# A change to a kernel

A Trainium2 kernel in raw Bass. Each change is traced through the code before it is run; then its result is given, and at the end why.

## The inputs

From the reference program:

~~~python
kernel_name = 'mk_hybrid_d1_jaxref_r4_37da21'
~~~

The reference program's inputs, by name, type and shape:

~~~text
L0_attn_a_x: float32 [2, 2048, 256]
L0_attn_a_Wqkv: float32 [256, 192]
L0_attn_a_Wout: float32 [64, 256]
L0_attn_a_bout: float32 [256]
L0_attn_b_Wq: float32 [256, 256]
L0_attn_b_bq: float32 [256]
L0_attn_b_Wk: float32 [256, 256]
L0_attn_b_bk: float32 [256]
L0_attn_b_Wv: float32 [256, 256]
L0_attn_b_bv: float32 [256]
L0_attn_b_Wo: float32 [256, 256]
L0_attn_b_bo: float32 [256]
L0_ffn_ln_gamma: float32 [256]
L0_ffn_ln_beta: float32 [256]
L0_ffn_abel_w: float32 [256, 256]
L0_ffn_abel_b: float32 [256]
L0_ffn_moe_gate_w: float32 [256, 8]
L0_ffn_moe_gate_b: float32 [8]
L0_ffn_ew1: float32 [8, 256, 512]
L0_ffn_eb1: float32 [8, 512]
L0_ffn_ew2: float32 [8, 512, 256]
L0_ffn_eb2: float32 [8, 256]
L0_ffn_gens: float32 [3, 256, 256]
L0_ffn_gc_w: float32 [512, 1]
L0_ffn_gc_b: float32 [1]
~~~

## The kernel

This version passes the check below. Parts that the changes do not touch are left out, as marked.

~~~python
from collections import namedtuple
from contextlib import ExitStack
import concourse.bass as bass
from concourse import mybir
F32, F32R, BF16, I32 = mybir.dt.float32, mybir.dt.float32r, mybir.dt.bfloat16, mybir.dt.int32
ACT, ALU, AX = mybir.ActivationFunctionType, mybir.AluOpType, mybir.AxisListType
P = 128
# ... lines 8 to 14 stand in the diff
    E, _, H = d["L0_ffn_ew1"].shape
    NROT = d["L0_ffn_gens"].shape[0]
    HEADS = 8
    DH = HD // HEADS
    T = B * N
    NT = T // P
    BT = N // P
    KC = C // P
    HC = H // P
    GT = BANK // P
    NG = NT // GT
    SLOTS = 2 * T // P + E - 1
    REGION = T + P
    CW = C + 2
    WORK = 7168
    ROUTE = 669
# ... lines 31 to 34 left out
    with ctx:
# ... lines 36 to 38 left out
        def sem(name):
            taken.append(nc.alloc_semaphore(name))
# ... lines 41 to 49 left out
        xs = sb("xs", [P, NT, C])
        rows = under("rows", [P, 2, 2, (KC + HC) * P], F32)
        queries = under("queries", [P, 3, 2, KC, BANK], F32)
        xh = sb("xh", [P, NT, CW])
        keys = under("keys", [P, BT // GT, 2, KC, BANK], F32)
        low2_in = under("low2_in", [P, E, HC, C], F32)
        ab = sb("ab", [P, NT, C])
# ... lines 57 to 59 left out
        abw = sb("abw", [P, KC, C + E])
# ... lines 61 to 73 left out
        ident = sb("ident", [P, P])
        identb = sb("identb", [P, P], BF16)
        causal = sb("causal", [P, P], BF16)
        tri = sb("tri", [P, P], BF16)
        onesb = sb("onesb", [P, P], BF16)
        onesf = sb("onesf", [1, P])
        mhalf = sb("mhalf", [P, 2 * GT])
        eidx = sb("eidx", [P, E])
        ebase = sb("ebase", [P, E])
        steps = sb("steps", [P, NT])
        sidx = sb("sidx", [P, SLOTS])
        zero = sb("zero", [P, CW])
        token = sb("token", [P, NT])
# ... lines 87 to 91 left out
        work = sb("work", [P, WORK])
        bank = ctx.enter_context(nc.psum_tensor("bank", [P, 8, BANK], F32))
# ... lines 94 to 98 left out
        xs_out = nc.dram_tensor("residual", (NG, P, GT * C), F32).ap()
        ab_out = nc.dram_tensor("dense", (NG, P, GT * C), F32).ap()
# ... lines 101 to 126 left out
        def cols(view, bc):
            return view.unsqueeze(len(view.shape)).to_broadcast(list(view.shape) + [bc])
# ... lines 129 to 147 left out
        def psum(b, n=1):
            return bank[:, b:b + n, :].rearrange("p a b -> p (a b)")
        def copy(eng, o, i, scale=1.0):
            return eng.activation(o, i, ACT.Copy, scale=scale)
        def raised(eng, o, i):
            return eng.activation(o, i, ACT.Copy, bias=1.0)
# ... lines 154 to 251 left out
                    def then(ins):
                        nonlocal n
                        n += 1
                        ins.then_inc(order, 1)
                        pool.wait_ge(order, n)
# ... lines 257 to 293 left out
                    def then(ins):
                        nonlocal n
                        n += 1
                        ins.then_inc(dve, 1)
                        v.wait_ge(dve, n)
# ... lines 299 to 507 left out
        def after(eng, semaphore, value):
            if not isinstance(value, int) or value >= 1:
                eng.wait_ge(semaphore, value)
# ... lines 511 to 537 left out
            def roots(self, pool, n, many=1):
                u = n % self.ring
                at = slice(u * 2 * GT, (u + many) * 2 * GT)
                pool.wait_ge(self.arg_ok, 2 * (n + many))
                pool.tensor_tensor(self.roots_[:, at], self.args[:, at], mhalf[:, 0:1].to_broadcast([P, many * 2 * GT]), ALU.pow).then_inc(self.root_ok, 1)
# ... lines 543 to 545 left out
            def count_one(self, ins):
                self.count += 1
                ins.then_inc(self.semaphore, 1)
            def settle(self, eng):
                eng.wait_ge(self.semaphore, self.count)
        qT = work[0:HD + 1, 0:T]
        route = Arena(work[:, WORK - ROUTE:WORK])
        zab = route.take(NT)
        oh = route.take(2 * NT, E, dt=BF16).rearrange("p (k t) e -> p k t e", k=2)
        dtop, wts = route.take(NT), route.take(NT, 2)
        slot = route.take(2, NT, dt=I32)
        either = route.take(2 * SLOTS)
        texp, trow = (either[:, q * SLOTS:(q + 1) * SLOTS].bitcast(I32) for q in range(2))
        texpf = route.take(SLOTS)
# ... lines 560 to 623 left out
                    def normalise(g):
                        u = g % 2
                        nrm.statistics(v, g, xs[:, g * GT:(g + 1) * GT, :])
                        v.wait_ge(nrm.root_ok, g + 1)
                        v.scalar_tensor_tensor(nb[u], nrm.sum[u], -0.5, nrm.root[u][:, 0, :], ALU.mult, ALU.mult
                                               ).then_inc(nb_ok, 1)
                        v.wait_ge(nb_ok, g + 1)
                        after(v, lnT_ps, g - 1)
                        for t in range(GT):
                            v.tensor_scalar(ln[u][:, t, :], xs[:, g * GT + t, :], nrm.root[u][:, 0, t:t + 1],
                                            nb[u][:, t:t + 1], ALU.mult, ALU.add).then_inc(ln_ok, 1)
# ... lines 635 to 664 left out
                    def turn(n):
                        act.wait_ge(fold_T, n + 1)
                        after(act, fold_Y, n - 1)
                        copy(act, ew2T[n % 2].rearrange("p c h -> p (c h)"), bank[:, 2, :]).then_inc(fold_TS, 1)
# ... lines 669 to 702 left out
                    def turn(n):
                        after(pe, fold_TS, n)
                        turn_half(pe, n, 2).then_inc(fold_T, 1)
# ... lines 706 to 748 left out
        def mixture(r):
# ... lines 750 to 782 left out
            RING = 4
# ... lines 784 to 821 left out
            spilled = [s(f"spilled{k}") for k in range(4)]
            BACK = 32 * NG // 4
            RETURNED = ((xs, xs_out), (ab, ab_out)) if r == 1 else ((xs, xs_out),)
# ... lines 825 to 830 stand in the diff
            PASS = ROUNDS * RING
            TURNS = (SLOTS - 1 - FIRST) // PASS
            HALF = GT // 2
            assert GT == 4
            TAIL = FIRST + TURNS * PASS
# ... lines 836 to 841 stand in the diff
            def over_tiles(eng, step=None, run=None):
                run = run or (lambda tiles: [step(*t) for t in tiles])
# ... lines 844 to 857 left out
            def normalise(v, g):
                u, q = g % 2, g % nrm.ring
                v.wait_ge(nrm.root_ok, g + 1 if r == 1 or g < 4 else 3 + g // 2)
                after(v, res_ok, GT * (g - 1))
                for k in range(2):
                    v.scalar_tensor_tensor(nb[u][:, k, :], nrm.sum[q], -0.5, nrm.root[q][:, k, :], ALU.mult, ALU.mult
                                           ).then_inc(nb_ok, 1)
# ... lines 865 to 915 stand in the diff
                    e, hs = half(FOLDS + n)
                    v.wait_ge(fold_ok, n + 1)
# ... lines 918 to 980 stand in the diff
                def copy_x(j, k, turn):
# ... lines 982 to 984 left out
                    v.scalar_tensor_tensor(f32r(q[:, 1]), bank[:, k % 2, 0:C], 1.0, q[:, 0], ALU.add, ALU.subtract).then_inc(xrT_ok, 1)
# ... lines 986 to 1032 left out
                def last_tile(g, k):
                    if 0 <= g < NG:
# ... lines 1035 to 1039 left out
                        src = (ab[:, g * GT + t, :], q[:, t, 0, 0:C], q[:, t, 1, 0:C])[k]
                        v.scalar_tensor_tensor(o, src, part, o, ALU.mult, ALU.add).then_inc(last_ok, 1)
                for g in range(NG + 2) if r == 1 else ():
                    u = g % 2
# ... lines 1044 to 1050 stand in the diff
                        small(v.scalar_tensor_tensor(z[u], z[u], gcb[:], zab[:, tiles(g)], ALU.add, ALU.add))
                        last_tile(g - 1, 1)
                        order.settle(v)
# ... lines 1054 to 1061 stand in the diff
                        for h in range(2):
                            whole(g - 2, h)
                    else:
                        for k in range(3):
                            last_tile(g - 1, k)
# ... lines 1067 to 1085 stand in the diff
                def fetch(j):
                    at = pool.value_load(trow[0:1, j:j + 1], min_val=0, max_val=E * REGION)
# ... lines 1088 to 1090 left out
                for j in range(SLOTS):
# ... lines 1092 to 1095 left out
                    pool.wait_ge(back_ok, past + j + 1)
# ... lines 1097 to 1111 stand in the diff
                        sp.dma_start(ew2[:, :, e, :], high2[e].rearrange("p (h c) -> p h c", h=HC)).then_inc(low_ld, 16)
                assert E == NG
                EARLY = 2
                def store_fold(n):
                    e, hs = half(FOLDS + n)
                    sp.wait_ge(rest_ok, n + 1)
# ... lines 1118 to 1130 stand in the diff
                for e in range(E):
# ... lines 1132 to 1153 left out
                if r == 0:
                    for k in range(4):
                        sp.wait_ge(spilled[k], BACK + 16 * NG // 4)
                y = yg[0:2 * T, :].rearrange("(t p k) c -> p t (k c)", p=P, k=2)
                for g in range(NG) if r == 1 else ():
                    after(sp, mix_ps, 2 * (g - RING + 1))
                    after(sp, last_ok, 3 * (g - RING + 1))
                    sp.dma_start(res[g % RING].rearrange("p t k c -> p t (k c)"), y[:, tiles(g), :]).then_inc(y_ld[g % RING][0], 16)
                if r == 1:
                    o = out.rearrange("b (n p) c -> p (b n) c", p=P)
                    for g in range(NG):
                        sp.wait_ge(x2_ok, 2 * (g + 1))
# ... lines 1166 to 1171 stand in the diff
                    after(act, fold_Y, n)
                    copy(act, late_T.rearrange("p c h -> p (c h)"), bank[:, 0, :]).then_inc(fold_TS, 1)
                def folded_late(n):
# ... lines 1175 to 1197 stand in the diff
                act.activation(dtop, dtop, ACT.Exp).then_inc(ed_ok, 1)
                act.wait_ge(bias_ps, 1)
                copy(act, bias.rearrange("p e c -> p (e c)"), psum(2, 4)).then_inc(bias_ok, 1)
# ... lines 1201 to 1203 left out
                def high_x(j, k):
                    act.wait_ge(xrT_ps, past + j + 1)
                    since(act, up_ps, j - 1)
                    raised(act, f32r(xrT[k % 2][:, 0]), bank[:, k % 2, 0:C]).then_inc(xhigh_ok, 1)
# ... lines 1208 to 1218 left out
                for g in range(NG) if r == 1 else ():
                    act.wait_ge(z_ok, g + 1)
                    act.activation(z[g % 2], z[g % 2], ACT.Exp, scale=-1.0).then_inc(ez_ok, 1)
                    act.wait_ge(gate_ok, 2 * (g + 1))
                    for t in range(BYP):
                        after(act, mix_ps, 2 * (g - 2) + t // HALF + 1)
                        parts = (gw2[g % 2][:, t, 0:1], gw2[g % 2][:, t, 1:2], shut[g % 2][:, t:t + 1])
                        for k, part in enumerate(parts):
# ... lines 1227 to 1239 stand in the diff
                    for t in range(GT):
                        last = pe.matmul(bank[:, t // 2, (t % 2) * C:(t % 2 + 1) * C],
                                         qT[:, (g * GT + t) * P:(g * GT + t + 1) * P], ctxm[:, g * B // NG, :],
                                         start=True, stop=True)
                    last.then_inc(att_ps, 1)
# ... lines 1245 to 1247 left out
                def fold_late(n):
# ... lines 1249 to 1300 stand in the diff
                    pe.wait_ge(turning_ld, 16)
# ... lines 1302 to 1304 left out
                pe.wait_ge(run_ok, NG)
                pe.wait_ge(lg_ok, NG)
                pe.matmul(bank[:, 6, 0:E], onesb[:], run[NG % 2], start=True, stop=True).then_inc(rank_ps, 1)
                pe.wait_ge(xT_ok, NG)
                pe.wait_ge(gelu_ok, NG)
# ... lines 1310 to 1385 left out
                for g in range(NG) if r == 1 else ():
                    for t in range(BYP):
# ... lines 1388 to 1391 left out
                        src = (res[g % RING][:, t, 0, 0:C], res[g % RING][:, t, 1, 0:C], ab[:, g * GT + t, :])
                        for k in range(3):
# ... lines 1394 to 1400 stand in the diff
            x.take(2, KC, BANK)
# ... lines 1402 to 1404 left out
# ... lines 1405 to 1410 stand in the diff
                ab_at.append(spare.take(GT, C))
            y_at = [y.rearrange("p t (k c) -> p t k c", k=2) for y in y_at]
            place = lambda g: g if g < 3 else 0
# ... lines 1414 to 1428 left out
# ... lines 1429 to 1434 stand in the diff
            assert KC * C == BANK and KC == 2
# ... lines 1436 to 1471 left out
            def vector(v):
# ... lines 1473 to 1509 left out
                def normalise(g):
                    u = g % 2
                    v.wait_ge(nrm.root_ok, g + 1)
                    v.scalar_tensor_tensor(nb, nrm.sum[u], -0.5, nrm.root[u][:, 0, :], ALU.mult, ALU.mult).then_inc(nb_ok, 1)
                    v.wait_ge(nb_ok, g + 1)
                    after(v, lnT_ps, KC * g)
                    for t in range(GT):
                        v.tensor_scalar(ln[:, t, :], xs[:, g * GT + t, :], nrm.root[u][:, 0, t:t + 1],
                                        nb[:, t:t + 1], ALU.mult, ALU.add).then_inc(ln_ok, 1)
# ... lines 1519 to 1571 left out
                for n in range(NR + 1):
# ... lines 1573 to 1578 stand in the diff
                        low_shares(n - 1, slice(2, None))
# ... lines 1580 to 1583 left out
                    elif n < NR:
# ... lines 1585 to 1598 left out
                        if n >= 1:
# ... lines 1600 to 1612 stand in the diff
                    if n < NR and now + 2 < NG:
# ... lines 1614 to 1625 left out
            def scalar(act):
# ... lines 1627 to 1647 left out
                def exponential(n):
# ... lines 1649 to 1652 left out
                    act.activation(prob[n % 2][:, 0:(i + 1) * P], psum(0, 4)[:, 0:(i + 1) * P], ACT.Exp,
                                   bias=nmax[:, i:i + 1], accum_out=rsum[:, i:i + 1]).then_inc(exp_ok, 1)
                for q in (WA, WVO):
                    copy(act, f32r(whigh[:, WHIGH + q]), flat(weights_in[q])).then_inc(whigh_ok, 1)
# ... lines 1657 to 1662 left out
                for h in range(2):
# ... lines 1664 to 1671 stand in the diff
# ... lines 1672 to 1677 left out
                    elif n < NR:
# ... lines 1679 to 1689 left out
                        if n >= 1:
                            high_shares(n - 1, slice(2, None))
# ... lines 1692 to 1697 stand in the diff
                def split(o, left, right, start, stop):
                    for q, (x, y) in enumerate(((0, 0), (0, 1), (1, 0))):
                        last = pe.matmul(o, f32r(left(x)), f32r(right(y)), start=(start and q == 0), stop=(stop and q == 2),
                                         skip_group_check=True)
# ... lines 1702 to 1747 left out
                def turn(n, c):
                    k = at[n, c]
                    after(pe, pT_ok, k - 1)
                    for q in range(blocks(n, c)):
                        last = pe.transpose(bank[:, 4 + k % 2, q * P:(q + 1) * P],
                                            prob[n % 2][:, (c * GT + q) * P:(c * GT + q + 1) * P], ident[:])
                    last.then_inc(pT_ps, 1)
# ... lines 1755 to 1775 left out
                for h in range(2):
# ... lines 1777 to 1788 stand in the diff
# ... lines 1789 to 1792 left out
                    elif n < NR:
# ... lines 1794 to 1802 left out
                        if g and q == 3:
                            for j in range(KC):
# ... lines 1805 to 1817 stand in the diff
        order = Order("v_order")
        loop_sems = {x: sem("loop_" + x) for x in ("spot", "back", "zy", "y", "xrT_ps", "xhigh", "xrT", "up_ps", "hid", "hidT_ps", "hhigh",
                                                   "hidT", "down_ps")}
        first, last = mixture(0), mixture(1)
# ... lines 1822 to 1869 left out
~~~

## The check

Each version is built for the chip and then run in the instruction-level simulator with its race detector on. The run must end, and the outputs must be finite and agree with the reference within bounds. A version can fail by a data race, a semaphore race, a deadlock, NaN or inf, wrong values, a read of memory that it has not written, or a refusal by the build. The simulator fills memory that was never written with NaN and refuses most reads of bytes that still belong to an earlier tile. The race detector takes semaphore waits and drains, with what follows from them, as order. Queue order serves between TensorE's matmuls and transposes, except in the row-tile case below; on another engine it does not order a compute instruction's write after an earlier compute instruction's read, whatever the distance. It also counts as data races, when nothing orders them, two engines on one PSUM bank and 32-partition quadrant, reads included; two matmuls from different row tiles of one tiling mode into one bank and quadrant; and two Pool instructions in which different Q7 cores both read or both write the same 16 partitions, the cores being counted from each operand's start partition. A wait on an engine's compute instruction covers its earlier compute instructions. Most reads of SBUF or PSUM bytes last written under another tensor's name are refused, padding included.

## Change 1, to the kernel above

~~~diff
--- before.py
+++ after.py
@@ -8,7 +8,8 @@
 EPS = 1e-5
 BANK = 512
 LOWEST = -3.0e38
-Stage = namedtuple("Stage", "sync gpsimd vector scalar tensor norm early_rows turn_rows statistics")
+Early = namedtuple("Early", "first_rows rows_of choose locate turn raise_ residual route logits rank turn_rows")
+Stage = namedtuple("Stage", "sync gpsimd vector scalar tensor norm statistics early")
 def build(nc, d, out):
     B, N, C = d["L0_attn_a_x"].shape
     HD = d["L0_attn_a_Wout"].shape[0]
@@ -825,6 +826,7 @@
             if r == 1:
                 y_ld = [(spilled[k], BACK + 32 * NG // 4) for k in range(RING)]
                 z_ok, ez_ok, gate_ok, x2_ok, o_st = s("z"), s("ez"), s("gate"), s("x2"), s("stored")
+                xe_ps, xe_ok = s("first_xT_ps"), s("first_xT")
                 dg_ok, mix_ps, last_ok = s("diagonals"), s("mix_ps"), s("last_tile")
             FIRST = 2 * RING - 1
             ROUNDS = 2
@@ -836,6 +838,15 @@
             ranks = bank[:, 7, 0:GT * E].rearrange("p (t e) -> p t e", t=GT)
             logits = bank[:, 6 if r == 0 else 1, 0:GT * E].rearrange("p (t e) -> p t e", t=GT)
             tiles = lambda g: slice(g * GT, (g + 1) * GT)
+            EARLY_GROUPS = 3 if r == 1 else 0
+            ORDER = [3, 0, 4, 1, 5, 2, 6, 7] if r == 1 else list(range(NG))
+            step_of = {g: p for p, g in enumerate(ORDER)}
+            assert all(step_of[g] < step_of[g + 4] for g in range(NG - 4))
+            if r == 0:
+                place = [xh[:, tiles(g), :] for g in range(NG)]
+            else:
+                place = [xh[:, tiles(q), :] if q is not None else work[:, T:T + GT * CW].rearrange("p (t c) -> p t c", t=GT)
+                         for q in (6, 7, None, 0, 1, 2, 3, 4)]
             def since(eng, semaphore, value):
                 if not isinstance(value, int) or value >= 1:
                     eng.wait_ge(semaphore, past + value)
@@ -865,51 +876,57 @@
                 v.tensor_scalar(c1[u], nrm.root[q][:, 0, :], 1.0, None, ALU.add).then_inc(nb_ok, 1)
                 v.wait_ge(nb_ok, 3 * (g + 1))
                 for t in range(GT):
-                    v.tensor_scalar(xh[:, g * GT + t, 0:C], xs[:, g * GT + t, :], nrm.root[q][:, 1, t:t + 1],
+                    v.tensor_scalar(place[g][:, t, 0:C], xs[:, g * GT + t, :], nrm.root[q][:, 1, t:t + 1],
                                     nb[u][:, 1, t:t + 1], ALU.mult, ALU.add).then_inc(xh_ok, 1)
-            def early_rows(v):
-                normalise(v, 0)
+            def then(v, ins):
+                order.count_one(ins)
+                order.settle(v)
+            eb = eidx[:].unsqueeze(1).to_broadcast([P, GT, E])
+            def best(v, src, m, i, onehot):
+                then(v, v.tensor_reduce(m, src, AX.X, ALU.max))
+                then(v, v.tensor_tensor(eq, src, cols(m, E), ALU.is_ge))
+                then(v, v.tensor_tensor(cand, eq, eb, ALU.mult))
+                then(v, v.tensor_reduce(i, cand, AX.X, ALU.min))
+                then(v, v.tensor_tensor(onehot, eb, cols(i, E), ALU.is_equal))
+            def choose(v, g):
+                found = lg[g % 2]
+                oh1, oh2 = oh[:, 0, tiles(g), :], oh[:, 1, tiles(g), :]
+                v.wait_ge(lg_ok, g + 1)
+                best(v, found, m1, i1, oh1)
+                v.scalar_tensor_tensor(place[g][:, :, C], token[:, tiles(g)], float(E), i1, ALU.subtract, ALU.subtract
+                                       ).then_inc(rows_ok, 1)
+                v.tensor_scalar(place[g][:, :, C + 1], i1, float(E), None, ALU.add).then_inc(rows_ok, 1)
+                then(v, v.scalar_tensor_tensor(found, oh1, LOWEST, found, ALU.mult, ALU.add))
+                best(v, found, m2, i2, oh2)
+                v.tensor_tensor(cnt[g % 2], oh1, oh2, ALU.add).then_inc(cnt_ok, 1)
+                v.tensor_tensor(dtop[:, tiles(g)], m2, m1, ALU.subtract).then_inc(d_ok, 1)
+                v.wait_ge(cnt_ok, g + 1)
+                csum = found[:, 0]
+                then(v, v.tensor_reduce(csum, cnt[g % 2].rearrange("p t e -> p e t"), AX.X, ALU.add))
+                v.tensor_tensor(run[(g + 1) % 2], run[g % 2], csum, ALU.add).then_inc(run_ok, 1)
+                v.wait_ge(run_ok, g + 1)
+            def locate(v, g):
+                v.wait_ge(rank_ps, g + 1)
+                pos = lg[g % 2]
+                v.tensor_tensor(pos, ranks,
+                                ebase[:].unsqueeze(1).to_broadcast([P, GT, E]), ALU.add).then_inc(pos_ok, 1)
+                v.wait_ge(pos_ok, g + 1)
+                then(v, v.tensor_tensor(mine, oh[:, :, tiles(g), :], pos.unsqueeze(1).to_broadcast([P, 2, GT, E]), ALU.mult))
+                then(v, v.tensor_reduce(posf, mine, AX.X, ALU.add))
+                v.tensor_copy(slot[:, :, tiles(g)], posf).then_inc(slot_ok, 1)
+            def rows_of(v, g):
+                normalise(v, g)
+            def choose_first(v, g):
+                if g == 0:
+                    then(v, v.memset(run[0], 0.0))
+                choose(v, g)
+            def first_rows(v):
+                normalise(v, EARLY_GROUPS)
             def vector(v):
-                def then(ins):
-                    order.count_one(ins)
-                    order.settle(v)
-                eb = eidx[:].unsqueeze(1).to_broadcast([P, GT, E])
-                def best(src, m, i, onehot):
-                    then(v.tensor_reduce(m, src, AX.X, ALU.max))
-                    then(v.tensor_tensor(eq, src, cols(m, E), ALU.is_ge))
-                    then(v.tensor_tensor(cand, eq, eb, ALU.mult))
-                    then(v.tensor_reduce(i, cand, AX.X, ALU.min))
-                    then(v.tensor_tensor(onehot, eb, cols(i, E), ALU.is_equal))
-                def choose(g):
-                    found = lg[g % 2]
-                    oh1, oh2 = oh[:, 0, tiles(g), :], oh[:, 1, tiles(g), :]
-                    v.wait_ge(lg_ok, g + 1)
-                    best(found, m1, i1, oh1)
-                    v.scalar_tensor_tensor(xh[:, tiles(g), C], token[:, tiles(g)], float(E), i1, ALU.subtract, ALU.subtract
-                                           ).then_inc(rows_ok, 1)
-                    v.tensor_scalar(xh[:, tiles(g), C + 1], i1, float(E), None, ALU.add).then_inc(rows_ok, 1)
-                    then(v.scalar_tensor_tensor(found, oh1, LOWEST, found, ALU.mult, ALU.add))
-                    best(found, m2, i2, oh2)
-                    v.tensor_tensor(cnt[g % 2], oh1, oh2, ALU.add).then_inc(cnt_ok, 1)
-                    v.tensor_tensor(dtop[:, tiles(g)], m2, m1, ALU.subtract).then_inc(d_ok, 1)
-                    v.wait_ge(cnt_ok, g + 1)
-                    csum = found[:, 0]
-                    then(v.tensor_reduce(csum, cnt[g % 2].rearrange("p t e -> p e t"), AX.X, ALU.add))
-                    v.tensor_tensor(run[(g + 1) % 2], run[g % 2], csum, ALU.add).then_inc(run_ok, 1)
-                    v.wait_ge(run_ok, g + 1)
-                def locate(g):
-                    v.wait_ge(rank_ps, g + 1)
-                    pos = lg[g % 2]
-                    v.tensor_tensor(pos, ranks,
-                                    ebase[:].unsqueeze(1).to_broadcast([P, GT, E]), ALU.add).then_inc(pos_ok, 1)
-                    v.wait_ge(pos_ok, g + 1)
-                    then(v.tensor_tensor(mine, oh[:, :, tiles(g), :], pos.unsqueeze(1).to_broadcast([P, 2, GT, E]), ALU.mult))
-                    then(v.tensor_reduce(posf, mine, AX.X, ALU.add))
-                    v.tensor_copy(slot[:, :, tiles(g)], posf).then_inc(slot_ok, 1)
                 def dense_gate(g):
-                    v.wait_ge(gelu_ok, g + 1)
+                    v.wait_ge(gelu_ok, step_of[g] + 1)
                     for t in range(g * GT, (g + 1) * GT):
-                        after(v, zab_ok, t)
+                        after(v, zab_ok, GT * step_of[g] + t - g * GT)
                         v.scalar_tensor_tensor(prod, ab[:, t, :], 1.0, gcw[:, 1, :], ALU.mult, ALU.mult,
                                                accum_out=zab[:, t:t + 1]).then_inc(zab_ok, 1)
                 def rest_late(n):
@@ -918,63 +935,64 @@
                     after(v, late_st[n % 2], 16 * (n // 2))
                     v.tensor_tensor(late_rest[n % 2], bank[:, 1, :].rearrange("p (h c) -> p h c", h=HH), ew2[:, hs, e, :],
                                     ALU.subtract).then_inc(rest_ok, 1)
-                LATE = {NG // 2: (0,), NG // 2 + 1: (1,), NG // 2 + 2: (2, 3)}
+                LATE = {NG - 4: (0,), NG - 3: (1,), NG - 2: (2, 3)} if r == 0 else {NG - 3: (0,), NG - 2: (1,), NG - 1: (2, 3)}
                 assert NG == 8
-                then(v.memset(run[0], 0.0))
                 if r == 0:
+                    then(v, v.memset(run[0], 0.0))
                     statistics(v, 0)
                     statistics(v, 1)
                     normalise(v, 0)
                     statistics(v, 2)
-                normalise(v, 1)
-                if r == 0:
+                    normalise(v, 1)
                     statistics(v, 3)
-                for g in range(NG):
-                    choose(g)
-                    if g == 0:
-                        locate(g)
+                else:
+                    normalise(v, EARLY_GROUPS + 1)
+                for g in range(EARLY_GROUPS, NG):
+                    choose(v, g)
+                    if g == EARLY_GROUPS:
+                        locate(v, g)
                     if g + 2 < NG:
                         normalise(v, g + 2)
                     if r == 0 and g + 4 < NG:
                         statistics(v, g + 4)
-                    if r == 1 and g == 0:
+                    if r == 1 and g == EARLY_GROUPS:
                         statistics(v, NG - 1)
-                    if g >= 1:
-                        locate(g)
-                    for h in LATE.get(g, ()):
-                        dense_gate(h)
+                    if g > EARLY_GROUPS:
+                        locate(v, g)
+                    for p in LATE.get(g, ()):
+                        dense_gate(ORDER[p])
                     if r == 0 and g == NG - 1:
                         rest_late(0)
                 v.wait_ge(rank_ps, NG + 1)
-                then(v.tensor_copy(total, bank[:, 6, 0:E]))
-                then(v.tensor_tensor(ends, total, ebase[:], ALU.add))
+                then(v, v.tensor_copy(total, bank[:, 6, 0:E]))
+                then(v, v.tensor_tensor(ends, total, ebase[:], ALU.add))
                 v.tensor_copy(tails, ends).then_inc(tables_ok, 1)
-                then(v.memset(ones, 1.0))
-                then(v.tensor_tensor(cmpn, cols(total, NT), steps[:].unsqueeze(1).to_broadcast([P, E, NT]), ALU.is_gt))
-                then(v.tensor_reduce(ntile, cmpn, AX.X, ALU.add))
-                then(v.tensor_tensor_scan(tincl, ones[:, 0:E], ntile, 0.0, ALU.mult, ALU.add))
+                then(v, v.memset(ones, 1.0))
+                then(v, v.tensor_tensor(cmpn, cols(total, NT), steps[:].unsqueeze(1).to_broadcast([P, E, NT]), ALU.is_gt))
+                then(v, v.tensor_reduce(ntile, cmpn, AX.X, ALU.add))
+                then(v, v.tensor_tensor_scan(tincl, ones[:, 0:E], ntile, 0.0, ALU.mult, ALU.add))
                 sx = cols(sidx[:], E - 1)
-                then(v.tensor_tensor(cmpt, sx, tincl[:, 0:E - 1].unsqueeze(1).to_broadcast([P, SLOTS, E - 1]), ALU.is_ge))
-                then(v.tensor_reduce(texpf, cmpt, AX.X, ALU.add))
+                then(v, v.tensor_tensor(cmpt, sx, tincl[:, 0:E - 1].unsqueeze(1).to_broadcast([P, SLOTS, E - 1]), ALU.is_ge))
+                then(v, v.tensor_reduce(texpf, cmpt, AX.X, ALU.add))
                 v.tensor_copy(texp, texpf).then_inc(tables_ok, 1)
-                then(v.tensor_tensor(weight, cmpt, ntile[:, 0:E - 1].unsqueeze(1).to_broadcast([P, SLOTS, E - 1]), ALU.mult))
-                then(v.tensor_reduce(row, weight, AX.X, ALU.add))
-                then(v.tensor_tensor(row, sidx[:], row, ALU.subtract))
-                then(v.tensor_scalar(tf, texpf, float(REGION), float(-E * REGION), ALU.mult, ALU.add))
-                then(v.scalar_tensor_tensor(row, row, float(P), tf, ALU.mult, ALU.add))
-                then(v.tensor_scalar(used, sidx[:], tincl[:, E - 1:E], None, ALU.is_lt))
-                then(v.tensor_tensor(row, row, used, ALU.mult))
-                then(v.tensor_scalar(row, row, float(E * REGION), None, ALU.add))
+                then(v, v.tensor_tensor(weight, cmpt, ntile[:, 0:E - 1].unsqueeze(1).to_broadcast([P, SLOTS, E - 1]), ALU.mult))
+                then(v, v.tensor_reduce(row, weight, AX.X, ALU.add))
+                then(v, v.tensor_tensor(row, sidx[:], row, ALU.subtract))
+                then(v, v.tensor_scalar(tf, texpf, float(REGION), float(-E * REGION), ALU.mult, ALU.add))
+                then(v, v.scalar_tensor_tensor(row, row, float(P), tf, ALU.mult, ALU.add))
+                then(v, v.tensor_scalar(used, sidx[:], tincl[:, E - 1:E], None, ALU.is_lt))
+                then(v, v.tensor_tensor(row, row, used, ALU.mult))
+                then(v, v.tensor_scalar(row, row, float(E * REGION), None, ALU.add))
                 v.tensor_copy(trow, row).then_inc(tables_ok, 1)
                 v.tensor_scalar(done, tincl, 1.0, float(past), ALU.max, ALU.add).then_inc(tables_ok, 1)
                 v.wait_ge(ed_ok, 1)
-                then(v.tensor_scalar(wts[:, :, 0], dtop, 1.0, None, ALU.add))
-                then(v.reciprocal(wts[:, :, 0], wts[:, :, 0]))
-                then(v.tensor_tensor(wts[:, :, 1], dtop, wts[:, :, 0], ALU.mult))
-                for g in range(NG // 2, NG):
-                    dense_gate(g)
+                then(v, v.tensor_scalar(wts[:, :, 0], dtop, 1.0, None, ALU.add))
+                then(v, v.reciprocal(wts[:, :, 0], wts[:, :, 0]))
+                then(v, v.tensor_tensor(wts[:, :, 1], dtop, wts[:, :, 0], ALU.mult))
+                for p in range(NG // 2, NG):
+                    dense_gate(ORDER[p])
                     if r == 0:
-                        rest_late(1 + g - NG // 2)
+                        rest_late(1 + p - NG // 2)
                 for n in range(1 + NG // 2, LATE_FOLDS):
                     rest_late(n)
                 v.wait_ge(zab_ok, NT)
@@ -1044,7 +1062,7 @@
                     if g < NG:
                         y_loaded, before = y_ld[g % RING]
                         v.wait_ge(y_loaded, before + 16 * (g // RING + 1))
-                        then(v.tensor_tensor(zz[u], res[g % RING][:, :, :, C], wts[:, tiles(g), :], ALU.mult))
+                        then(v, v.tensor_tensor(zz[u], res[g % RING][:, :, :, C], wts[:, tiles(g), :], ALU.mult))
                         small(v.tensor_reduce(z[u], zz[u], AX.X, ALU.add))
                         last_tile(g - 1, 0)
                         order.settle(v)
@@ -1054,8 +1072,8 @@
                         v.tensor_scalar(z[u], z[u], -87.0, None, ALU.max).then_inc(z_ok, 1)
                         last_tile(g - 1, 2)
                         v.wait_ge(ez_ok, g + 1)
-                        then(v.tensor_scalar(gate[u], z[u], 1.0, None, ALU.add))
-                        then(v.reciprocal(gate[u], gate[u]))
+                        then(v, v.tensor_scalar(gate[u], z[u], 1.0, None, ALU.add))
+                        then(v, v.reciprocal(gate[u], gate[u]))
                         after(v, dg_ok, 2 * (g - 1))
                         v.tensor_tensor(gw2[u], wts[:, tiles(g), :], cols(gate[u], 2), ALU.mult).then_inc(gate_ok, 1)
                         v.tensor_tensor(shut[u], z[u], gate[u], ALU.mult).then_inc(gate_ok, 1)
@@ -1067,19 +1085,19 @@
                         for h in range(2):
                             whole(g - 2, h)
             def gpsimd(pool):
-                for g in range(4 if r == 0 else NG - 1):
+                for g in range(4):
                     nrm.roots(pool, g)
                 for h in range(NG):
                     if r == 0 and h % 2 == 1 and h + 3 < NG:
                         nrm.roots(pool, h + 3, 2)
-                    if r == 1 and h == 1:
-                        nrm.roots(pool, NG - 1)
                     pool.wait_ge(rows_ok, 2 * (h + 1))
                     pool.wait_ge(slot_ok, h + 1)
                     for t in range(h * GT, (h + 1) * GT):
                         for k in range(2):
                             pool.indirect_dma_start(out=xg, out_offset=bass.IndirectOffsetOnAxis(ap=slot[:, k, t:t + 1], axis=0),
-                                                    in_=xh[:, t, :], in_offset=None).then_inc(scat, 16)
+                                                    in_=place[h][:, t - h * GT, :], in_offset=None).then_inc(scat, 16)
+                    if r == 1 and h + 4 < NG:
+                        nrm.roots(pool, h + 4)
                 pool.wait_ge(tables_ok, TROW)
                 pool.wait_ge(padded, 16 * E)
                 pool.wait_ge(scat, 16 * 2 * NT)
@@ -1097,15 +1115,16 @@
                     pool.indirect_dma_start(out=yg, out_offset=bass.IndirectOffsetOnAxis(ap=back[j % RING], axis=0),
                                             in_=yr[j % RING], in_offset=None).then_inc(y_st[j % RING], 16)
             def sync(sp):
-                def spill(g):
+                def spill(p):
+                    g = ORDER[p]
                     sp.wait_ge(res_ok, GT * (g + 1))
                     sp.dma_start(xs_out[g], xs[:, tiles(g), :].rearrange("p t c -> p (t c)")).then_inc(spilled[g % 4], 16)
-                    sp.wait_ge(gelu_ok, g + 1)
+                    sp.wait_ge(gelu_ok, p + 1)
                     sp.dma_start(ab_out[g], ab[:, tiles(g), :].rearrange("p t c -> p (t c)")).then_inc(spilled[g % 4], 16)
                 def fetch_weights(e):
                     after(sp, low_ld, WEIGHTS * e)
                     sp.wait_ge(spilled[e % 4], 32 * (e // 4 + 1))
-                    sp.wait_ge(zab_ok, GT * (e + 1))
+                    sp.wait_ge(zab_ok, GT * (step_of[e] + 1))
                     sp.dma_start(low1_in[:, e].rearrange("p c h -> p (c h)"), low1[e]).then_inc(low_ld, 16)
                     sp.dma_start(low2_in[:, e].rearrange("p h c -> p (h c)"), low2[e]).then_inc(low_ld, 16)
                     if r == 1:
@@ -1118,13 +1137,13 @@
                     sp.dma_start(low2[e][:, hs.start * C:hs.stop * C], late_rest[n % 2].rearrange("p h c -> p (h c)")).then_inc(late_st[n % 2], 16)
                     if n % 2:
                         sp.dma_start(high2[e].rearrange("p (h c) -> p h c", h=HC), ew2[:, :, e, :]).then_inc(late_high, 16)
-                for g in range(NG):
-                    if r == 0 and g == NG // 2 + 1:
+                for p in range(NG):
+                    if r == 0 and p == NG // 2 + 1:
                         sp.wait_ge(att_ps, NG)
                         sp.dma_start(late_R.rearrange("p c j -> p (c j)"), turning).then_inc(turning_ld, 16)
-                    spill(g)
-                    if 0 <= g - 3 < EARLY:
-                        fetch_weights(g - 3)
+                    spill(p)
+                    if 0 <= p - (3 if r == 0 else 5) < EARLY:
+                        fetch_weights(p - (3 if r == 0 else 5))
                 if r == 0:
                     store_fold(0)
                 sp.wait_ge(tables_ok, TAILS)
@@ -1166,6 +1185,18 @@
                         sp.wait_ge(last_ok, 3 * (g + 1))
                         sp.dma_start(o[:, tiles(g), :], xs[:, tiles(g), :]).then_inc(o_st, 16)
                     sp.wait_ge(o_st, 16 * NG)
+            def residual(act, g):
+                act.wait_ge(xh_ok, GT * (g + 1))
+                for t in range(GT):
+                    act.activation(xs[:, g * GT + t, :], xs[:, g * GT + t, :], ACT.Identity, scale=c1[g % 2][:, t:t + 1],
+                                   bias=nb[g % 2][:, 0, t:t + 1]).then_inc(res_ok, 1)
+            def raise_first(act, g, c):
+                act.wait_ge(xe_ps, KC * g + c + 1)
+                raised(act, xT[0][:, c, :], bank[:, 7, :]).then_inc(xe_ok, 1)
+            def logits_first(act, g):
+                act.wait_ge(lg_ps, g + 1)
+                after(act, slot_ok, g - 1)
+                copy(act, lg[g % 2], ranks).then_inc(lg_ok, 1)
             def scalar(act):
                 def turned_late(n):
                     act.wait_ge(fold_T, n + 1)
@@ -1175,23 +1206,22 @@
                     e, hs = half(FOLDS + n)
                     act.wait_ge(fold_Y, n + 1)
                     copy(act, f32r(ew2[:, hs, e, :]), bank[:, 1, :].rearrange("p (h c) -> p h c", h=HH)).then_inc(fold_ok, 1)
-                for g in range(NG + 1):
-                    if g < NG:
-                        act.wait_ge(xT_ps, g + 1)
-                        after(act, ab_ps, g - 1)
-                        raised(act, xT[g % 2].rearrange("p c n -> p (c n)"), psum(2, 2)).then_inc(xT_ok, 1)
-                        act.wait_ge(xh_ok, GT * (g + 1))
-                        for t in range(GT):
-                            act.activation(xs[:, g * GT + t, :], xs[:, g * GT + t, :], ACT.Identity, scale=c1[g % 2][:, t:t + 1],
-                                           bias=nb[g % 2][:, 0, t:t + 1]).then_inc(res_ok, 1)
+                for p in range(NG + 1):
+                    g = ORDER[p] if p < NG else None
+                    if p < NG:
+                        act.wait_ge(xT_ps, p + 1)
+                        after(act, ab_ps, p - 1)
+                        raised(act, xT[p % 2].rearrange("p c n -> p (c n)"), psum(2, 2)).then_inc(xT_ok, 1)
+                    if p < NG and g >= EARLY_GROUPS:
+                        residual(act, g)
                         act.wait_ge(lg_ps, g + 1)
                         after(act, slot_ok, g - 1)
                         copy(act, lg[g % 2], logits).then_inc(lg_ok, 1)
-                    if g >= 1:
-                        act.wait_ge(ab_ps, g)
-                        act.activation(ab[:, tiles(g - 1), :].rearrange("p t c -> p (t c)"), psum(4, 2), ACT.Gelu
+                    if p >= 1:
+                        act.wait_ge(ab_ps, p)
+                        act.activation(ab[:, tiles(ORDER[p - 1]), :].rearrange("p t c -> p (t c)"), psum(4, 2), ACT.Gelu
                                        ).then_inc(gelu_ok, 1)
-                    if r == 0 and g == NG:
+                    if r == 0 and p == NG:
                         turned_late(0)
                         folded_late(0)
                 act.wait_ge(d_ok, NG)
@@ -1227,13 +1257,48 @@
                             last = copy(act, dg[g % 2][:, 3 * t + k, :], ident[:], part)
                         if t % HALF == HALF - 1 or t == BYP - 1:
                             last.then_inc(dg_ok, 1)
-            def turn_rows(pe, g):
+            def turn_rows(pe, p):
+                g = ORDER[p]
                 pe.wait_ge(xh_ok, GT * (g + 1))
-                after(pe, xT_ok, g)
+                after(pe, xT_ok, p)
                 for c in range(KC):
                     for t in range(GT):
-                        last = pe.transpose(bank[:, 2 + c, t * P:(t + 1) * P], xh[:, g * GT + t, c * P:(c + 1) * P], ident[:])
+                        last = pe.transpose(bank[:, 2 + c, t * P:(t + 1) * P], place[g][:, t, c * P:(c + 1) * P], ident[:])
                 last.then_inc(xT_ps, 1)
+            def times(pe, o, of, t, some):
+                for c in range(KC):
+                    last = pe.matmul(o, of[:, c, t * P:(t + 1) * P], abw[:, c, some], start=(c == 0), stop=(c == KC - 1))
+                return last
+            def turn_first(pe, g, c):
+                pe.wait_ge(xh_ok, GT * (g + 1))
+                after(pe, xe_ok, KC * g + c)
+                if c == 0:
+                    after(pe, lg_ok, g)
+                else:
+                    after(pe, pos_ok, g)
+                for t in range(GT):
+                    last = pe.transpose(bank[:, 7, t * P:(t + 1) * P], place[g][:, t, c * P:(c + 1) * P], ident[:])
+                last.then_inc(xe_ps, 1)
+            def route_first(pe, g):
+                pe.wait_ge(xe_ok, KC * (g + 1))
+                for t in range(GT):
+                    last = times(pe, ranks[:, t, :], xT[0], t, slice(C, C + E))
+                last.then_inc(lg_ps, 1)
+            def rank(pe, g):
+                pe.wait_ge(cnt_ok, g + 1)
+                after(pe, run_ok, g)
+                after(pe, pos_ok, g)
+                if g + 1 < EARLY_GROUPS:
+                    pe.wait_ge(xe_ok, KC * (g + 1) + 1)
+                o = ranks
+                pe.matmul(o, tri[:], cnt[g % 2], start=True, stop=False, skip_group_check=True)
+                pe.matmul(o, onesb[:], run[g % 2].unsqueeze(1).to_broadcast([P, GT, E]), start=False, stop=False,
+                          skip_group_check=True)
+                for t in range(GT - 1):
+                    m = GT - 1 - t
+                    last = pe.matmul(o[:, t + 1:, :], onesb[:], cnt[g % 2][:, t:t + 1, :].to_broadcast([P, m, E]),
+                                     start=False, stop=(t == GT - 2), skip_group_check=True)
+                last.then_inc(rank_ps, 1)
             def tensor(pe):
                 def attend(g):
                     after(pe, x1_ok, 2 * g)
@@ -1249,52 +1314,40 @@
                     pe.wait_ge(fold_TS, n + 1)
                     after(pe, rest_ok, n)
                     fold_half(pe, 1, late_T, late_R).then_inc(fold_Y, 1)
-                def times(o, g, t, some):
-                    for c in range(KC):
-                        last = pe.matmul(o, xT[g % 2][:, c, t * P:(t + 1) * P], abw[:, c, some], start=(c == 0), stop=(c == KC - 1))
-                    return last
                 def route(g):
-                    pe.wait_ge(xT_ok, g + 1)
+                    pe.wait_ge(xT_ok, step_of[g] + 1)
                     after(pe, lg_ok, g)
                     for t in range(GT):
-                        last = times(logits[:, t, :], g, t, slice(C, C + E))
+                        last = times(pe, logits[:, t, :], xT[step_of[g] % 2], t, slice(C, C + E))
                     last.then_inc(lg_ps, 1)
-                def dense(g):
-                    after(pe, gelu_ok, g)
+                def dense(p):
+                    pe.wait_ge(xT_ok, p + 1)
+                    after(pe, gelu_ok, p)
                     for t in range(GT):
-                        last = times(bank[:, 4 + t // 2, t % 2 * C:(t % 2 + 1) * C], g, t, slice(0, C))
+                        last = times(pe, bank[:, 4 + t // 2, t % 2 * C:(t % 2 + 1) * C], xT[p % 2], t, slice(0, C))
                     last.then_inc(ab_ps, 1)
-                def rank(g):
-                    pe.wait_ge(cnt_ok, g + 1)
-                    after(pe, run_ok, g)
-                    after(pe, pos_ok, g)
-                    o = ranks
-                    pe.matmul(o, tri[:], cnt[g % 2], start=True, stop=False, skip_group_check=True)
-                    pe.matmul(o, onesb[:], run[g % 2].unsqueeze(1).to_broadcast([P, GT, E]), start=False, stop=False,
-                              skip_group_check=True)
-                    for t in range(GT - 1):
-                        m = GT - 1 - t
-                        last = pe.matmul(o[:, t + 1:, :], onesb[:], cnt[g % 2][:, t:t + 1, :].to_broadcast([P, m, E]),
-                                         start=False, stop=(t == GT - 2), skip_group_check=True)
-                    last.then_inc(rank_ps, 1)
                 if r == 0:
                     attend(0)
                     attend(1)
                     attend(2)
-                for g in range(NG + 1):
-                    if g < NG and (r == 0 or g >= 1):
-                        turn_rows(pe, g)
-                    if r == 0 and g + 3 < NG:
-                        attend(g + 3)
-                    if g >= 2:
-                        dense(g - 1)
-                    if g == 1:
-                        rank(0)
-                    if g < NG:
-                        route(g)
-                    if g >= 2:
-                        rank(g - 1)
-                    if g == 1:
+                chosen = []
+                for p in range(NG + 1):
+                    routed = p < NG and ORDER[p] >= EARLY_GROUPS
+                    if p < NG and (r == 0 or p >= 1):
+                        turn_rows(pe, p)
+                    if r == 0 and p + 3 < NG:
+                        attend(p + 3)
+                    if p >= 2:
+                        dense(p - 1)
+                    if p == 1:
+                        rank(pe, chosen.pop())
+                    if routed:
+                        route(ORDER[p])
+                    if chosen:
+                        rank(pe, chosen.pop())
+                    if routed:
+                        chosen.append(ORDER[p])
+                    if p == 1:
                         dense(0)
                 if r == 0:
                     pe.wait_ge(x1_ok, 2 * NG)
@@ -1394,7 +1447,9 @@
                             last = pe.matmul(o, dg[g % 2][:, 3 * t + k, :], src[k], start=(k == 0), stop=(k == 2))
                         if t % HALF == HALF - 1 or t == BYP - 1:
                             last.then_inc(mix_ps, 1)
-            return Stage(sync, gpsimd, vector, scalar, tensor, nrm, early_rows, turn_rows, statistics)
+            early = Early(first_rows, rows_of, choose_first, locate, turn_first, raise_first, residual, route_first, logits_first, rank,
+                          turn_rows)
+            return Stage(sync, gpsimd, vector, scalar, tensor, nrm, statistics, early)
         def attention(after_it):
             x = Arena(flat(xh))
             prob = [x.take(N) for _ in range(2)]
@@ -1405,6 +1460,7 @@
             w.take(2, BANK)
             ln = w.take(GT, C)
             ab_at = [w.take(GT, C)]
+            w.take(GT * (CW - C))
             for later in (flat(ab), flat4(ew2)):
                 spare = Arena(later[:, NT * C // 2:])
                 y_at.append(spare.take(GT, 2 * CW))
@@ -1429,6 +1485,7 @@
             pT_ps, pT_ok, pv_ok, inv_ok, x3_ok = sem("b_pT_ps"), sem("b_pT"), sem("b_pv"), sem("b_inv"), sem("b_x3")
             GB = NG // B
             NR = NT
+            EARLY, EARLY_FROM = 3, NR - 4
             chunks = [(n, c) for n in range(NR) for c in range(n % BT // GT + 1)]
             at = {x: k for k, x in enumerate(chunks)}
             tiles = lambda g: slice(g * GT, (g + 1) * GT)
@@ -1573,6 +1630,8 @@
                     g, q = ahead(n)
                     if n >= 1:
                         low_shares(n - 1, slice(0, 2))
+                    if EARLY_FROM < n <= EARLY_FROM + EARLY:
+                        after_it.early.choose(v, n - EARLY_FROM - 1)
                     if switching(n):
                         for j in range(KC):
                             low_queries(SWITCH, j)
@@ -1600,13 +1659,17 @@
                             low_shares(n - 1, slice(2, None))
                             if n == NR - 1:
                                 v.wait_ge(pT_ps, at[n - 1, (n - 1) % BT // GT] + 1)
-                                after_it.early_rows(v)
+                                after_it.early.first_rows(v)
+                            if n > EARLY_FROM:
+                                after_it.early.locate(v, n - EARLY_FROM - 1)
                             finish(n - 1)
                         if n == BT - 1:
                             low_keys(SWITCH, 1)
                     else:
                         low_shares(n - 1, slice(2, None))
                         finish(n - 1)
+                    if EARLY_FROM - 1 <= n < EARLY_FROM + EARLY - 1:
+                        after_it.early.rows_of(v, n - EARLY_FROM + 1)
                     now = n // GT
                     if n < NR and n % GT == 0 and now + 1 < NG:
                         normalise(now + 1)
@@ -1664,8 +1727,11 @@
                     high_values(0, h)
                 for n in range(NR + 1):
                     g, q = ahead(n)
+                    early = n - EARLY_FROM if EARLY_FROM <= n < EARLY_FROM + EARLY else None
                     if n >= 1:
                         high_shares(n - 1, slice(0, 2))
+                    if early is not None:
+                        after_it.early.raise_(act, early, 0)
                     if n < NR and n % GT == 1 and n // GT + 2 < NG:
                         open_gate(n // GT + 2)
                     if switching(n):
@@ -1692,6 +1758,10 @@
                         exponential(n)
                         if n == BT - 1:
                             high_keys(SWITCH, 1)
+                        if early is not None:
+                            after_it.early.raise_(act, early, 1)
+                            after_it.early.residual(act, early)
+                            after_it.early.logits(act, early)
                     else:
                         high_shares(n - 1, slice(2, None))
             def tensor(pe):
@@ -1777,12 +1847,15 @@
                     value_part(0, h)
                 for n in range(NR + 1):
                     g, q = ahead(n)
+                    early = n - EARLY_FROM if EARLY_FROM <= n < EARLY_FROM + EARLY else None
                     if n >= 1:
                         pe.wait_ge(exp_ok, n)
                         for c in range(min(2, (n - 1) % BT // GT + 1)):
                             turn(n - 1, c)
                         if n == NR:
-                            after_it.turn_rows(pe, 0)
+                            after_it.early.turn_rows(pe, 0)
+                    if early is not None:
+                        after_it.early.turn(pe, early, 0)
                     if switching(n):
                         for j in range(KC):
                             query_part(SWITCH, j)
@@ -1805,13 +1878,18 @@
                                 query_part(g, j)
                         if n == BT - 1:
                             key_part(SWITCH, 0)
+                        if EARLY_FROM < n <= EARLY_FROM + EARLY:
+                            after_it.early.rank(pe, n - EARLY_FROM - 1)
                         if n >= 1:
                             weigh_row(n - 1)
+                        if early is not None:
+                            after_it.early.turn(pe, early, 1)
+                            after_it.early.route(pe, early)
                         if n == BT - 1:
                             key_part(SWITCH, 1)
                     else:
                         weigh_row(n - 1)
-            return Stage(sync, gpsimd, vector, scalar, tensor, None, None, None, None)
+            return Stage(sync, gpsimd, vector, scalar, tensor, None, None, None)
         weights()
         context()
         release(1)
~~~

### Trace

1. The hunks, in order.
 - `Stage` loses `early_rows`/`turn_rows` and gains `early`.
 - New semaphores `xe_ps`, `xe_ok`.
 - `EARLY_GROUPS`, `ORDER`, `step_of`, and `place` (row homes in `xh` and `work`).
 - Vector helpers move out to mixture scope. The choose/locate loop starts at group 3 for r=1.
 - `then` takes `v` in the combine code.
 - Pool: `roots` spread over the scatter loop, sources read through `place`.
 - Sync: spills in `ORDER`, weights fetched two steps later, waits use `step_of`.
 - Scalar: `residual`, `raise_first`, `logits_first`. Tensor: `turn_first`, `route_first`, `rank`, and loops by `p`.
 - Attention: 8 words of padding after `ab_at[0]`, early calls at n = 27 to 32.

2. Sizes. `assert KC * C == BANK and KC == 2` gives C = 256, CW = 258; with `assert GT == 4` and NG = 8, NT = 32, T = 4096. `work[:, T:T + GT * CW]` is words 4096 to 5128, and the route arena starts at 7168 - 669 = 6499, so those two are disjoint. In `xh`, homes 6, 7, 0, 1, 2, 3, 4 are distinct. No two groups share a home.

3. Do the early homes hit live attention data? Groups 0 and 1 take `xh` words 6192 to 8256. Were N 2048 (B = 2), the two `prob` rows would end at 4096 and the bare `x.take(2, KC, BANK)` at 6144, so words above it could only be something like a load slot. `open_gate` reaches group 7 at n = 21 and `normalise(7)` runs at n = 24, while the first early write comes at the end of n = 27. Group 2 is written at n = 29. The new `w.take(GT * (CW - C))` grows 1024 to 1032, exactly one home. The base of `w` is left out, as are the places of `xT`, `lg` and the scratch. Nothing printed contradicts the fit.

4. Group 3 goes to `xh` words 0 to 1032 in `first_rows`, at n = 31, after `pT_ps` covers the last chunk of row 30. That is `prob[0]`, and row 31 uses `prob[1]`. Group 4 reaches into 2064, but runs in the mixture's vector part, after `finish` of the last row.

5. Roots. Do `normalise` waits deadlock? Pool gives roots 0 to 3 first, then root h+4 after scatter h. `normalise(4)` needs root 4, hence `slot_ok` 1 from `locate(0)` at n = 29. `normalise(5)` needs `locate(1)` at n = 30. `normalise(6)`, called at g = 4, needs `locate(2)`; `normalise(7)`, at g = 5, needs `locate(3)` and `statistics(7)`, both issued at g = 3. Every producer precedes its consumer.

6. Bank 7, first trips. At n = 28 PE does `turn_first(0,0)`; `xh_ok` 4 places it after vector's n = 27 work. ACT raises it (`xe_ok` 1), PE turns c = 1, ACT raises (`xe_ok` 2), then `route_first(0)` writes `ranks` and ACT copies (`lg_ok` 1). At n = 29 `turn_first(1,0)` waits `lg_ok` 1. `rank(0)` waits `cnt_ok` 1 and `xe_ok` 3, so ACT has read the transpose. `locate(0)` reads and gives `pos_ok` 1, which `turn_first(1,1)` awaits. Each change of reader is fenced.

7. Last early trip: at n = 31 `rank(2)` has no `xe_ok` wait. Could ACT still read bank 7 in `logits_first(2)`? `cnt_ok` 3 follows `choose(2)`, which waits `lg_ok` 3, so the copy has ended. `xT[0]` is rewritten by `raise_first(1,0)` only after `xe_ps` 3, later on PE than `route_first(0)`; the Trainium skill's tensor engine page states that matmuls complete in program order.

8. Deadlock in the attention loop? PE at n = 29 runs `rank(0)` before `weigh_row(28)`. It needs `choose(0)`, which comes right after `low_shares(28, 0:2)`, fed by turns already made, and ACT's `raise_(1,0)` after the matching high shares. `locate(0)` follows the remaining shares and precedes `finish`. No cycle appears. At n = 31 `first_rows` needs `res_ok` 8, from residuals at n = 28 and 29.

9. `nb`/`c1` slots: `normalise(2)` waits `res_ok` 4, met by `residual(0)`; normalise order stays 0 to 7, so `nb_ok` counts hold. `run[0]` is cleared in `choose_first` at g = 0 and settled. `lg[0]` is rewritten for group 2 after `slot_ok` 1.

10. Mixture PE for r=1: p=0 routes 3; p=1 ranks 3 and then runs `dense(0)`; p=2 routes 4; p=3 ranks 4; p=4 routes 5; p=5 ranks 5; p=6 routes 6; p=7 routes 7 and ranks 6; p=8 ranks 7. `chosen` is nonempty at the p=1 pop. For r=0 the sequence is the former one. ACT alternates `xT[p % 2]`, and `route` uses `step_of[g] % 2`, so they match. `gelu_ok` counts steps, and its readers use p or `step_of`.

11. Sync, r=1. `fetch_weights(0)` at p = 5 waits `spilled[0]` >= 32, but group 4 was spilled at p = 2, so 64 increments are in flight. Could group 4 stand in for group 0? The DMA page says completion is not FIFO, so on the chip it might. Formerly e = 0 had only group 0 issued. For e = 2, the wait 32 on `spilled[2]` would likewise come with group 6 issued in the former code, unless left-out lines intervene. The new assert keeps g before g+4. This is the change's weakest point; whether the check reports it is not decided by the printed lines.

12. The overwritten group: `zab_ok` 4*(1+1) = 8 covers groups 3 and 0 in `dense_gate` order, so `ab` group 0 has been read. LATE at g = 5, 6, 7 handles steps 0 to 3 with no wait on sync. Early `residual` writes `xs` groups 0 to 2, whose rows finished by n = 12.

13. Reused state: `choose` at n = 29 overwrites `oh` and `dtop`, whose first-mixture contents were spent before the gates closed at n = 21. Scatter sources stay untouched until read.

14. Weighing: bank 7 and slot protocols close by named waits, and no cycle was found. Remaining doubt lies in left-out placements and in the `spilled` wait. The riskiest new access is `turn_first` into bank 7, closed by `after(pe, pos_ok, g)` and `after(pe, lg_ok, g)`. The forecast is a pass.

Verdict before the run: it passes the check (chance of passing: 67 in 100).

### Result

The version failed with a semaphore race.

~~~text
SemaphoreRace: SP (I-1987) waits for semaphore $204 m1_spilled0 >= 32, which can be met by SP (I-1967) (incremented it to 16), SP (I-1969) (incremented it to 32) and also by SP (I-1971) (incremented it to 48), SP (I-1973) (incremented it to 64): on hardware the wait may pass after either.
~~~

## Why change 1 failed

Another version passed the same check. Against the failing version:

~~~diff
--- before.py
+++ after.py
@@ -846,7 +846,7 @@
                 place = [xh[:, tiles(g), :] for g in range(NG)]
             else:
                 place = [xh[:, tiles(q), :] if q is not None else work[:, T:T + GT * CW].rearrange("p (t c) -> p t c", t=GT)
-                         for q in (6, 7, None, 0, 1, 2, 3, 4)]
+                         for q in (6, 7, None, 0, 1, 2, 3, 5)]
             def since(eng, semaphore, value):
                 if not isinstance(value, int) or value >= 1:
                     eng.wait_ge(semaphore, past + value)
@@ -1123,7 +1123,7 @@
                     sp.dma_start(ab_out[g], ab[:, tiles(g), :].rearrange("p t c -> p (t c)")).then_inc(spilled[g % 4], 16)
                 def fetch_weights(e):
                     after(sp, low_ld, WEIGHTS * e)
-                    sp.wait_ge(spilled[e % 4], 32 * (e // 4 + 1))
+                    sp.wait_ge(spilled[e % 4], 32 * (e // 4 + 1 if r == 0 else 2))
                     sp.wait_ge(zab_ok, GT * (step_of[e] + 1))
                     sp.dma_start(low1_in[:, e].rearrange("p c h -> p (c h)"), low1[e]).then_inc(low_ld, 16)
                     sp.dma_start(low2_in[:, e].rearrange("p h c -> p (h c)"), low2[e]).then_inc(low_ld, 16)
~~~

In the second mixture, `ORDER = [3, 0, 4, 1, 5, 2, 6, 7]`. `spill(p)` issues two stores per group, each adding 16 to `spilled[g % 4]`. Group 0 goes out at p = 1 (16, 32) and group 4, on the same semaphore, at p = 2 (48, 64).

The new `fetch_weights(p - (3 if r == 0 else 5))` first runs for e = 0 at p = 5, and `32 * (e // 4 + 1)` asks for only 32. SP waits for `res_ok` and `gelu_ok` between the stores, but never for a store to finish. All four may therefore be in flight. Likely I-1967 and I-1969 are group 0, and I-1971 and I-1973 are group 4.

The rule in the message is that a wait must not be reachable through different increments. Before the change e = 0 was fetched at g = 3, with group 4 not yet issued.

The repair asks for 64 when r is 1, which only all four stores together can give: a cure. It also covers e = 1 (groups 1 and 5, fetched at p = 6). The other line of the repair moves group 7's home in `xh` from 4 to 5; it touches no semaphore and has no part in this race.

A chip is exposed too. The Trainium skill's DMA page says two DMAs in flight sharing a semaphore can let a wait pass early, and that completion is not FIFO. The wait could then pass while group 0 is still being stored (not run).

The trace in hindsight. Step 11 found the place and then let it go. It counted "64 increments are in flight" against the wait of 32, and cited that completion is not FIFO. It then wrote that "whether the check reports it is not decided by the printed lines".

It was decided. The check lists a semaphore race as a failure, and nothing in `spill` waits for a store before `fetch_weights(0)` waits on `spilled[0]`. The step itself noted the difference from the old order, where only group 0 had been issued on that semaphore.

It then weighed in e = 2 of the former code, whose surroundings are not printed, and the new `assert`. That `assert` orders only the issue of g before g + 4; it does not order completion. The step also did not carry the count on to e = 1 (groups 1 and 5, at p = 6).

Step 14 then placed this doubt below bank 7, whose fences do close, and forecast a pass.

To carry over. When DMA issues are reordered or a wait is moved later, list for each semaphore every increment issued before the wait. If DMA increments among them total more than the awaited value, and no wait or drain, with what follows from it, separates them or shows them landed before the wait, the wait is a semaphore race.
